# Three-layer adjacency-masked graph attention network with layer normalisation

A Trainium2 kernel in raw Bass, and a series of changes to it. Each change is traced through the code, then its result is given.

The kernel runs 3 phases of 32 steps; a step handles two 128-row tiles, each holding two 64-node graphs, while all 64 tiles stay in `rows`. For each tile ScalarE builds `source`, TensorE transposes it, and ScalarE and Vector split the result into high and low parts in `node_t`, which feed the left, right and self projections and the scores. Masked exponentials pass through `edge`, `edge3`, `edge_block` and `edge_bank` into `attn_t`; `weigh` applies them to `side_parts`, and Vector adds the scaled self term and normalises `context`. GpSimd computes low parts, triangle masks and reciprocal square roots, and the sync engine issues the DMAs. Every engine has its own software-pipelined `body`, and counting semaphores alone order the engines.

## The inputs

The reference program's inputs, by name, type and shape:

~~~text
x: float32 [128, 64, 384]
adj: float32 [128, 64, 64]
L0_gnn_Wl: float32 [2, 384, 384]
L0_gnn_bl: float32 [2, 384]
L0_gnn_Ws: float32 [2, 384, 384]
L0_gnn_bs: float32 [2, 384]
L0_gnn_Wr: float32 [2, 384, 384]
L0_gnn_br: float32 [2, 384]
L0_gnn_ln_w: float32 [2, 384]
L0_gnn_ln_b: float32 [2, 384]
L1_gnn_W_left: float32 [384, 384]
L1_gnn_b_left: float32 [384]
L1_gnn_W_self: float32 [384, 384]
L1_gnn_b_self: float32 [384]
L1_gnn_W_right: float32 [384, 384]
L1_gnn_b_right: float32 [384]
L1_gnn_gamma: float32 [384]
L1_gnn_beta: float32 [384]
~~~

## The kernel

This version passes the check below.

~~~python
import concourse.bass as bass
from concourse import mybir
from contextlib import ExitStack
F32 = mybir.dt.float32
F32R = mybir.dt.float32r
ALU = mybir.AluOpType
ACT = mybir.ActivationFunctionType
AX = mybir.AxisListType
P = 128
NODES = 64
D = 384
CH = D // P
TILES = 64
PAIRS = TILES // 2
PHASES = 3
STEPS = PHASES * PAIRS
SCALE = float(D) ** -0.5
LN_EPS = 1e-5
GNN_EPS = 1e-12
GUARD = 1e-10
HI, LO = 0, 1
LEFT, RIGHT, SELF = 0, 1, 2
ROW_GAMMA, ROW_BETA, ROW_LEFT, ROW_RIGHT, ROW_SELF = range(5)
PIECES = 3 * CH + 1
HALVES = (slice(0, NODES), slice(NODES, P))
class Step:
    def __init__(self, phase, half, parity):
        self.half, self.parity = half, parity
        self.n = 2 * half + parity
        self.phase = self.n // PAIRS if isinstance(half, int) else phase
        self.g = self.n - PAIRS * self.phase
        self.normal = self.n - (PAIRS if self.phase == 2 else 0)
    def ahead(self, k):
        parity = self.parity + k
        return Step(self.phase, self.half + parity // 2, parity % 2)
    def exists(self):
        return not isinstance(self.n, int) or 0 <= self.n < STEPS
    def tile(self, k):
        return 2 * self.n + k
    def slot(self, k):
        return bass.ds(2 * self.g + k, 1)
def at_least(eng, sem, value):
    if not isinstance(value, int) or value > 0:
        eng.wait_ge(sem, value)
def walk(eng, body):
    for phase in range(PHASES):
        first, last = phase * PAIRS // 2, (phase + 1) * PAIRS // 2 - 1
        body(Step(phase, first, 0))
        body(Step(phase, first, 1))
        with eng.Fori(first + 1, last) as half:
            body(Step(phase, half, 0))
            body(Step(phase, half, 1))
        body(Step(phase, last, 0))
        body(Step(phase, last, 1))
def adj_gnn_program(nc, x, adj, weights, vectors, identity, triangles, out):
    x_pairs = x.rearrange("(g k p) d -> g p k d", k=2, p=P)
    out_pairs = out.rearrange("(g k p) d -> g p k d", k=2, p=P)
    ctx = ExitStack()
    with ctx:
        def sb(name, shape, dt=F32):
            return ctx.enter_context(nc.sbuf_tensor(name, shape, dt))
        def bank(name):
            return ctx.enter_context(nc.psum_tensor(name, [P, 512], F32))
        def sem(name):
            return ctx.enter_context(nc.semaphore(name))
        rows = sb("rows", [P, TILES, D])
        weight = sb("weight", [P, 2, 3, CH, 2, D], F32R)
        piece = sb("piece", [P, 2, D])
        vector_rows = sb("vector_rows", [P, 4, D])
        self_bias = sb("self_bias", [P, 2, D], F32R)
        one_64th = sb("one_64th", [P, P], F32R)
        ident = sb("ident", [P, P])
        tri = sb("tri", [P, 3, NODES])
        source = sb("source", [P, 2, D])
        node_t = sb("node_t", [P, 2, 2, CH, 2, P], F32R)
        side_rows = sb("side_rows", [P, 2, D])
        side_parts = sb("side_parts", [P, 2, 2, D], F32R)
        cross = sb("cross", [P, 2, NODES])
        score = sb("score", [P, 2, NODES])
        prob = sb("prob", [P, 2, NODES])
        edge = sb("edge", [P, 2, NODES])
        edge3 = sb("edge3", [P, 2, 3, NODES])
        edge_block = sb("edge_block", [P, 2, 2, P])
        attn_t = sb("attn_t", [P, 2, 2, 2, P], F32R)
        adj_in = sb("adj_in", [P, 2, 2, NODES])
        context = sb("context", [P, 2, D])
        io = sb("io", [P, 2, 2, D])
        row_max = sb("row_max", [P, 2])
        total = sb("total", [P, 2, 2])
        kept = sb("kept", [P, 2])
        diag = sb("diag", [P, 2, 2])
        den = sb("den", [P, 2])
        den_sq = sb("den_sq", [P, 2, 2])
        stats = sb("stats", [P, 2, 6])
        moments = sb("moments", [P, 2, 2])
        spread = sb("spread", [P, 2])
        rstd = sb("rstd", [P, 2])
        in_stats = sb("in_stats", [P, 2, 6])
        in_moments = sb("in_moments", [P, 2, 2])
        in_spread = sb("in_spread", [P, 2])
        in_rstd = sb("in_rstd", [P, 2])
        in_shift = sb("in_shift", [P, 2])
        scalars = sb("scalars", [P, 5])
        minus_half, ln_eps, gate = scalars[:, 0:2], scalars[:, 2:4], scalars[:, 4:5]
        side_bank = [bank("left_bank"), bank("right_bank")]
        self_bank = bank("self_bank")
        context_bank = bank("context_bank")
        node_bank = bank("node_bank")
        score_bank = bank("score_bank")
        edge_bank = bank("edge_bank")
        scores4 = score_bank[:, :].rearrange("p (k a j) -> p k a j", k=2, a=2)
        node_3 = node_bank[:, 0:D].rearrange("p (c r) -> p c r", c=CH)
        constants_in = sem("constants_in")
        piece_in = [sem("piece_in0"), sem("piece_in1")]
        side_rows_in = sem("side_rows_in")
        norm_rows_in = sem("norm_rows_in")
        x_in = [sem("x_in0"), sem("x_in1")]
        residual_in = [sem("residual_in0"), sem("residual_in1")]
        adj_arrived = [sem("adj_arrived0"), sem("adj_arrived1")]
        out_written = [sem("out_written0"), sem("out_written1")]
        consts_set = sem("consts_set")
        piece_hi = sem("piece_hi")
        piece_lo = sem("piece_lo")
        in_stats_done = sem("in_stats_done")
        in_stats_raw = sem("in_stats_raw")
        in_spread_done = sem("in_spread_done")
        in_rstd_done = sem("in_rstd_done")
        in_shift_done = sem("in_shift_done")
        source_ready = sem("source_ready")
        node_moved = sem("node_moved")
        node_hi = sem("node_hi")
        node_lo = sem("node_lo")
        scored = sem("scored")
        cross_copied = sem("cross_copied")
        score_summed = sem("score_summed")
        max_done = sem("max_done")
        shift_done = sem("shift_done")
        exp_done = sem("exp_done")
        edge_done = sem("edge_done")
        edge3_done = sem("edge3_done")
        kept_done = sem("kept_done")
        diag_done = sem("diag_done")
        den_done = sem("den_done")
        den_sq_done = sem("den_sq_done")
        blocks_placed = sem("blocks_placed")
        edges_moved = sem("edges_moved")
        attn_hi = sem("attn_hi")
        attn_lo = sem("attn_lo")
        side_product = [sem("left_product"), sem("right_product")]
        side_biased = [sem("left_biased"), sem("right_biased")]
        side_hi = [sem("left_hi"), sem("right_hi")]
        side_lo = [sem("left_lo"), sem("right_lo")]
        self_product = sem("self_product")
        self_scaled = sem("self_scaled")
        context_product = sem("context_product")
        context_done = sem("context_done")
        stats_done = sem("stats_done")
        moments_done = sem("moments_done")
        spread_done = sem("spread_done")
        rstd_done = sem("rstd_done")
        centred = sem("centred")
        normed = sem("normed")
        post_done = sem("post_done")
        block = ctx.enter_context(nc.Block())
        @block.sync
        def _(sp):
            def load_x(s):
                at_least(sp, in_stats_done, 2 * s.n - 2)
                sp.dma_start(rows[:, bass.ds(2 * s.g, 2), :],
                             x_pairs[bass.ds(s.g, 1)].rearrange("g p k d -> p (g k) d")).then_inc(x_in[s.parity], 16)
            def load_residual(s):
                at_least(sp, post_done, s.tile(0) - 2)
                sp.dma_start(io[:, s.parity], x_pairs[bass.ds(s.g, 1)].rearrange("g p k d -> p (g k) d"))\
                  .then_inc(residual_in[s.parity], 16)
            def load_adj(s):
                at_least(sp, edge_done, s.n - 1)
                sp.dma_start(adj_in[:, s.parity], adj[:, bass.ds(2 * s.g, 2), :]).then_inc(adj_arrived[s.parity], 16)
            def load_piece(phase, i):
                n = phase * PIECES + i
                at_least(sp, piece_lo, n - 1)
                src = weights[phase, i] if i < 3 * CH else vectors[phase, ROW_SELF].partition_broadcast(P)
                sp.dma_start(piece[:, n % 2], src).then_inc(piece_in[n % 2], 16)
            def load_side_rows(phase):
                for side in (LEFT, RIGHT):
                    at_least(sp, side_biased[side], 2 * PAIRS * phase)
                    sp.dma_start(vector_rows[:, ROW_LEFT + side], vectors[phase, ROW_LEFT + side].partition_broadcast(P))\
                      .then_inc(side_rows_in, 16)
            def load_norm_rows(phase):
                at_least(sp, post_done, 2 * PAIRS * phase)
                for v in (ROW_GAMMA, ROW_BETA):
                    sp.dma_start(vector_rows[:, v], vectors[phase, v].partition_broadcast(P)).then_inc(norm_rows_in, 16)
            def store(s):
                at_least(sp, post_done, s.tile(2))
                sp.dma_start(out_pairs[bass.ds(s.g, 1)].rearrange("g p k d -> p (g k) d"), io[:, s.parity])\
                  .then_inc(out_written[s.parity], 16)
            def body(s):
                prev, nxt, after = s.ahead(-1), s.ahead(1), s.ahead(2)
                if isinstance(s.n, int) and s.g == 0 and s.phase > 0:
                    load_side_rows(s.phase)
                if after.exists() and after.phase == 0:
                    load_x(after)
                if after.exists():
                    load_adj(after)
                if nxt.exists() and nxt.phase == 1:
                    load_residual(nxt)
                if isinstance(s.n, int) and s.g == 0 and s.phase > 0:
                    load_norm_rows(s.phase)
                if prev.exists() and prev.phase == 2:
                    store(prev)
                if isinstance(s.n, int) and s.g >= PAIRS - 2 and s.phase + 1 < PHASES:
                    for i in range(PIECES // 2):
                        load_piece(s.phase + 1, (s.g - PAIRS + 2) * (PIECES // 2) + i)
            load_x(Step(0, 0, 0))
            sp.dma_start(ident[:, :], identity).then_inc(constants_in, 16)
            load_piece(0, 0)
            load_adj(Step(0, 0, 0))
            sp.dma_start(tri[:, :, :], triangles).then_inc(constants_in, 16)
            load_piece(0, 1)
            load_x(Step(0, 0, 1))
            load_side_rows(0)
            load_adj(Step(0, 0, 1))
            for i in range(2, PIECES):
                load_piece(0, i)
            load_norm_rows(0)
            walk(sp, body)
            store(Step(2, STEPS // 2 - 1, 1))
            for parity in range(2):
                sp.wait_ge(out_written[parity], 16 * PAIRS // 2)
        @block.tensor
        def _(pe):
            def transpose_nodes(s, k):
                pe.wait_ge(source_ready, s.tile(k) + 1)
                at_least(pe, node_lo, s.tile(k))
                for c in range(CH):
                    mm = nc.tensor.transpose(node_bank[:, c * P:(c + 1) * P], source[:, k, c * P:(c + 1) * P], ident[:, :])
                mm.then_inc(node_moved, 1)
            def scores(s):
                pe.wait_ge(node_hi, s.tile(2))
                pe.wait_ge(node_lo, s.tile(2))
                at_least(pe, score_summed, 2 * s.n)
                for k in range(2):
                    for c in range(CH):
                        t = node_t[:, s.parity, k, c].rearrange("p a r -> p (a r)")
                        nc.tensor.matmul(score_bank[:, k * 256:(k + 1) * 256], t[:, 0:P], t,
                                         start=(c == 0), stop=False, skip_group_check=True)
                        mm = nc.tensor.matmul(score_bank[:, k * 256:k * 256 + P], t[:, P:2 * P], t[:, 0:P],
                                              start=False, stop=(c == CH - 1), skip_group_check=True)
                mm.then_inc(scored, 1)
            def transpose_edges(s):
                pe.wait_ge(blocks_placed, 2 * s.n + 2)
                at_least(pe, attn_lo, s.n)
                for k in range(2):
                    for ul in range(2):
                        at = (2 * k + ul) * P
                        mm = nc.tensor.transpose(edge_bank[:, at:at + P], edge_block[:, k, ul], ident[:, :])
                mm.then_inc(edges_moved, 1)
            def project(s, k, w, bank, done):
                for c in range(CH):
                    for a, b in ((HI, HI), (HI, LO), (LO, HI)):
                        last = w != SELF and (c, a) == (CH - 1, LO)
                        mm = nc.tensor.matmul(bank[:, 0:D], node_t[:, s.parity, k, c, a], weight[:, s.phase % 2, w, c, b],
                                              start=(c == 0 and a == b), stop=last)
                if w == SELF:
                    mm = nc.tensor.matmul(bank[:, 0:D], one_64th[:, :], self_bias[:, s.phase % 2], start=False, stop=True)
                mm.then_inc(done, 1)
            def project_side(s, k, side):
                if side == LEFT:
                    pe.wait_ge(node_hi, s.tile(k) + 1)
                    pe.wait_ge(node_lo, s.tile(k) + 1)
                at_least(pe, side_biased[side], s.tile(k))
                project(s, k, side, side_bank[side], side_product[side])
            def project_self(s, k):
                at_least(pe, self_scaled, s.tile(k))
                project(s, k, SELF, self_bank, self_product)
            def weigh(s, k):
                pe.wait_ge(attn_hi, s.n + 1)
                pe.wait_ge(attn_lo, s.n + 1)
                at_least(pe, context_done, s.tile(k))
                for side in (LEFT, RIGHT):
                    pe.wait_ge(side_hi[side], s.tile(k) + 1)
                    pe.wait_ge(side_lo[side], s.tile(k) + 1)
                    for a, b in ((HI, HI), (HI, LO), (LO, HI)):
                        mm = nc.tensor.matmul(context_bank[:, 0:D], attn_t[:, a, k, side], side_parts[:, side, b],
                                              start=(side == LEFT and a == b), stop=(side == RIGHT and a == LO))
                mm.then_inc(context_product, 1)
            def body(s):
                prev, nxt = s.ahead(-1), s.ahead(1)
                if isinstance(s.n, int) and s.g == 0:
                    pe.wait_ge(piece_lo, (s.phase + 1) * PIECES)
                project_side(s, 0, LEFT)
                if prev.exists():
                    weigh(prev, 1)
                if nxt.exists():
                    transpose_nodes(nxt, 0)
                project_side(s, 0, RIGHT)
                transpose_edges(s)
                if nxt.exists():
                    transpose_nodes(nxt, 1)
                project_self(s, 0)
                project_side(s, 1, LEFT)
                weigh(s, 0)
                if nxt.exists():
                    scores(nxt)
                project_side(s, 1, RIGHT)
                project_self(s, 1)
            pe.wait_ge(constants_in, 32)
            pe.wait_ge(consts_set, 1)
            start = Step(0, 0, 0)
            transpose_nodes(start, 0)
            transpose_nodes(start, 1)
            scores(start)
            walk(pe, body)
            weigh(Step(2, STEPS // 2 - 1, 1), 1)
        @block.scalar
        def _(act):
            def fill_source(s, k):
                at_least(act, node_moved, s.tile(k) - 1)
                if s.phase == 1:
                    nc.scalar.activation(source[:, k:k + 1], rows[:, s.slot(k)], ACT.Copy).then_inc(source_ready, 1)
                else:
                    act.wait_ge(in_shift_done, s.normal + 1)
                    nc.scalar.activation(source[:, k:k + 1], rows[:, s.slot(k)], ACT.Identity, bias=in_shift[:, k:k + 1],
                                         scale=in_rstd[:, k:k + 1]).then_inc(source_ready, 1)
            def split_nodes(s, k):
                act.wait_ge(node_moved, s.tile(k) + 1)
                nc.scalar.activation(node_t[:, s.parity, k, :, HI], node_3, ACT.Relu).then_inc(node_hi, 1)
            def copy_cross(s):
                act.wait_ge(scored, s.n + 1)
                at_least(act, score_summed, 2 * s.n)
                for h, half in enumerate(HALVES):
                    nc.scalar.activation(cross[half], scores4[half, :, 1, h * NODES:(h + 1) * NODES], ACT.Copy)\
                      .then_inc(cross_copied, 1)
            def exponentials(s):
                act.wait_ge(shift_done, s.n + 1)
                at_least(act, edge_done, s.n)
                for k in range(2):
                    nc.scalar.activation(prob[:, k], score[:, k], ACT.Exp, scale=SCALE,
                                         accum_out=total[:, s.parity, k:k + 1]).then_inc(exp_done, 1)
            def place_blocks(s):
                act.wait_ge(edge3_done, s.n + 1)
                at_least(act, edges_moved, s.n)
                for h, half in enumerate(HALVES):
                    nc.scalar.activation(edge_block[half, :, :, h * NODES:(h + 1) * NODES], edge3[half, :, 0:2], ACT.Copy)\
                      .then_inc(blocks_placed, 1)
            def split_edges(s):
                act.wait_ge(edges_moved, s.n + 1)
                nc.scalar.activation(attn_t[:, HI].rearrange("p k u r -> p (k u r)"), edge_bank[:, :], ACT.Copy).then_inc(attn_hi, 1)
            def split_side(s, k, side):
                act.wait_ge(side_biased[side], s.tile(k) + 1)
                at_least(act, context_product, s.tile(k))
                nc.scalar.activation(side_parts[:, side, HI], side_rows[:, side], ACT.Copy).then_inc(side_hi[side], 1)
            def scale_self(s, k):
                act.wait_ge(self_product, s.tile(k) + 1)
                act.wait_ge(diag_done, s.n + 1)
                at_least(act, post_done, s.tile(k) - 1)
                nc.scalar.activation(context[:, k], self_bank[:, 0:D], ACT.Identity,
                                     scale=diag[:, s.parity, k:k + 1]).then_inc(self_scaled, 1)
            def split_piece(phase, i):
                n = phase * PIECES + i
                act.wait_ge(piece_in[n % 2], 16 * (n // 2 + 1))
                to = weight[:, phase % 2, i // CH, i % CH, HI] if i < 3 * CH else self_bias[:, phase % 2]
                nc.scalar.activation(to, piece[:, n % 2], ACT.Copy).then_inc(piece_hi, 1)
            def body(s):
                prev, nxt, after = s.ahead(-1), s.ahead(1), s.ahead(2)
                if prev.exists():
                    scale_self(prev, 1)
                place_blocks(s)
                split_side(s, 0, LEFT)
                if nxt.exists():
                    split_nodes(nxt, 0)
                split_edges(s)
                split_side(s, 0, RIGHT)
                if nxt.exists():
                    split_nodes(nxt, 1)
                scale_self(s, 0)
                split_side(s, 1, LEFT)
                if nxt.exists():
                    copy_cross(nxt)
                    exponentials(nxt)
                split_side(s, 1, RIGHT)
                if after.exists():
                    fill_source(after, 0)
                    fill_source(after, 1)
                if isinstance(s.n, int) and s.g >= PAIRS - 2 and s.phase + 1 < PHASES:
                    for i in range(PIECES // 2):
                        split_piece(s.phase + 1, (s.g - PAIRS + 2) * (PIECES // 2) + i)
            start = Step(0, 0, 0)
            fill_source(start, 0)
            fill_source(start, 1)
            act.wait_ge(consts_set, 1)
            split_nodes(start, 0)
            split_nodes(start, 1)
            split_piece(0, 0)
            split_piece(0, 1)
            copy_cross(start)
            exponentials(start)
            for i in range(2, PIECES):
                split_piece(0, i)
            fill_source(start.ahead(1), 0)
            fill_source(start.ahead(1), 1)
            walk(act, body)
            scale_self(Step(2, STEPS // 2 - 1, 1), 1)
        @block.vector
        def _(dve):
            def input_stats(s, k):
                if s.phase == 0:
                    dve.wait_ge(x_in[s.parity], 16 * (s.half + 1))
                at_least(dve, in_rstd_done, s.normal)
                nc.vector.bn_stats(in_stats[:, k], rows[:, s.slot(k)]).then_inc(in_stats_raw, 1)
                dve.wait_ge(in_stats_raw, 2 * s.normal + k + 1)
                nc.vector.memset(gate[:, :], 0.0)
                nc.vector.bn_aggr(in_moments[:, k], in_stats[:, k]).then_inc(in_stats_done, 1)
            def input_shift(s):
                dve.wait_ge(in_rstd_done, s.normal + 1)
                at_least(dve, source_ready, s.tile(0))
                nc.vector.scalar_tensor_tensor(in_shift[:, :], in_moments[:, :, 0], -1.0, in_rstd[:, :],
                                               ALU.mult, ALU.mult).then_inc(in_shift_done, 1)
            def split_nodes(s, k):
                dve.wait_ge(node_hi, s.tile(k) + 1)
                nc.vector.scalar_tensor_tensor(node_t[:, s.parity, k, :, LO], node_3, 0.0,
                                               node_t[:, s.parity, k, :, HI].bitcast(F32),
                                               ALU.max, ALU.subtract).then_inc(node_lo, 1)
            def shift_scores(s):
                dve.wait_ge(cross_copied, 2 * s.n + 2)
                at_least(dve, exp_done, 2 * s.n)
                for h, half in enumerate(HALVES):
                    nc.vector.tensor_tensor(score[half], scores4[half, :, 0, h * NODES:(h + 1) * NODES], cross[half],
                                            ALU.add).then_inc(score_summed, 1)
                dve.wait_ge(score_summed, 2 * s.n + 2)
                nc.vector.tensor_reduce(row_max[:, :], score[:, :, :], op=ALU.max, axis=AX.X).then_inc(max_done, 1)
                dve.wait_ge(max_done, s.n + 1)
                nc.vector.tensor_tensor(score[:, :, :], score[:, :, :],
                                        row_max[:, :].unsqueeze(2).to_broadcast([P, 2, NODES]),
                                        ALU.subtract).then_inc(shift_done, 1)
            def edges(s):
                dve.wait_ge(exp_done, 2 * s.n + 2)
                dve.wait_ge(adj_arrived[s.parity], 16 * (s.half + 1))
                at_least(dve, edge3_done, s.n)
                nc.vector.tensor_tensor(edge[:, :, :], prob[:, :, :], adj_in[:, s.parity], ALU.mult).then_inc(edge_done, 1)
                dve.wait_ge(edge_done, s.n + 1)
                nc.vector.tensor_reduce(kept[:, :], edge[:, :, :], op=ALU.add, axis=AX.X).then_inc(kept_done, 1)
                dve.wait_ge(kept_done, s.n + 1)
                nc.vector.scalar_tensor_tensor(den[:, :], total[:, s.parity], GUARD, kept[:, :],
                                               ALU.mult, ALU.add).then_inc(den_done, 1)
            def diagonal(s):
                dve.wait_ge(edge3_done, s.n + 1)
                nc.vector.tensor_reduce(diag[:, s.parity], edge3[:, :, 2], op=ALU.add, axis=AX.X).then_inc(diag_done, 1)
                dve.wait_ge(den_done, s.n + 1)
                nc.vector.tensor_tensor(den_sq[:, s.parity], den[:, :], den[:, :], ALU.mult).then_inc(den_sq_done, 1)
            def split_edges(s):
                dve.wait_ge(attn_hi, s.n + 1)
                nc.vector.tensor_tensor(attn_t[:, LO].rearrange("p k u r -> p (k u r)"), edge_bank[:, :],
                                        attn_t[:, HI].rearrange("p k u r -> p (k u r)").bitcast(F32),
                                        ALU.subtract).then_inc(attn_lo, 1)
            def add_bias(s, k, side):
                dve.wait_ge(side_product[side], s.tile(k) + 1)
                at_least(dve, side_lo[side], s.tile(k))
                if isinstance(s.n, int) and s.g == 0:
                    dve.wait_ge(side_rows_in, 32 * (s.phase + 1))
                nc.vector.tensor_tensor(side_rows[:, side], side_bank[side][:, 0:D], vector_rows[:, ROW_LEFT + side],
                                        ALU.add).then_inc(side_biased[side], 1)
            def sum_context(s, k):
                dve.wait_ge(context_product, s.tile(k) + 1)
                dve.wait_ge(self_scaled, s.tile(k) + 1)
                nc.vector.tensor_tensor(context[:, k], context_bank[:, 0:D], context[:, k], ALU.add).then_inc(context_done, 1)
                dve.wait_ge(context_done, s.tile(k) + 1)
                nc.vector.bn_stats(stats[:, k], context[:, k]).then_inc(stats_done, 1)
                dve.wait_ge(stats_done, s.tile(k) + 1)
                nc.vector.memset(gate[:, :], 0.0)
                nc.vector.bn_aggr(moments[:, k], stats[:, k]).then_inc(moments_done, 1)
            def spreads(s):
                dve.wait_ge(moments_done, s.tile(2))
                dve.wait_ge(den_sq_done, s.n + 1)
                nc.vector.scalar_tensor_tensor(spread[:, :], den_sq[:, s.parity], GNN_EPS, moments[:, :, 1],
                                               ALU.mult, ALU.add).then_inc(spread_done, 1)
            def centre(s, k):
                if isinstance(s.n, int) and s.g == 0:
                    dve.wait_ge(norm_rows_in, 32 * (s.phase + 1))
                dve.wait_ge(moments_done, s.tile(k) + 1)
                nc.vector.scalar_tensor_tensor(context[:, k], context[:, k], moments[:, k, 0:1], vector_rows[:, ROW_GAMMA],
                                               ALU.subtract, ALU.mult).then_inc(centred, 1)
            def norm(s, k):
                dve.wait_ge(rstd_done, s.n + 1)
                dve.wait_ge(centred, s.tile(k) + 1)
                to, done = (rows[:, s.slot(k)], post_done) if s.phase == 0 else (context[:, k:k + 1], normed)
                nc.vector.scalar_tensor_tensor(to, context[:, k:k + 1], rstd[:, k:k + 1], vector_rows[:, ROW_BETA:ROW_BETA + 1],
                                               ALU.mult, ALU.add).then_inc(done, 1)
            def residual(s, k):
                dve.wait_ge(normed, s.tile(k) + 1 - 2 * PAIRS)
                if s.phase == 1:
                    dve.wait_ge(residual_in[s.parity], 16 * (s.half + 1 - PAIRS // 2))
                    other, to = io[:, s.parity, k:k + 1], rows[:, s.slot(k)]
                else:
                    at_least(dve, out_written[s.parity], 16 * (s.half - PAIRS))
                    other, to = rows[:, s.slot(k)], io[:, s.parity, k:k + 1]
                nc.vector.scalar_tensor_tensor(to, context[:, k:k + 1], 0.0, other, ALU.max, ALU.add).then_inc(post_done, 1)
            def body(s):
                prev, nxt, after = s.ahead(-1), s.ahead(1), s.ahead(2)
                normal = after.exists() and after.phase != 1
                add_bias(s, 0, LEFT)
                if prev.exists():
                    sum_context(prev, 1)
                    spreads(prev)
                    centre(prev, 0)
                if nxt.exists():
                    split_nodes(nxt, 0)
                diagonal(s)
                if prev.exists():
                    centre(prev, 1)
                add_bias(s, 0, RIGHT)
                if prev.exists():
                    norm(prev, 0)
                split_edges(s)
                if nxt.exists():
                    split_nodes(nxt, 1)
                if prev.exists():
                    norm(prev, 1)
                    if prev.phase > 0:
                        residual(prev, 0)
                        residual(prev, 1)
                if normal:
                    input_stats(after, 0)
                add_bias(s, 1, LEFT)
                if normal:
                    input_stats(after, 1)
                sum_context(s, 0)
                if nxt.exists():
                    shift_scores(nxt)
                add_bias(s, 1, RIGHT)
                if nxt.exists():
                    edges(nxt)
                if normal:
                    input_shift(after)
            start = Step(0, 0, 0)
            nc.vector.memset(edge_block[:, :, :, :], 0.0)
            nc.vector.memset(minus_half[:, :], -0.5)
            nc.vector.memset(ln_eps[:, :], LN_EPS)
            nc.vector.memset(one_64th[:, :].bitcast(F32), 1.0 / 64).then_inc(consts_set, 1)
            input_stats(start, 0)
            input_stats(start, 1)
            input_shift(start)
            split_nodes(start, 0)
            split_nodes(start, 1)
            shift_scores(start)
            edges(start)
            for k in range(2):
                input_stats(start.ahead(1), k)
            input_shift(start.ahead(1))
            walk(dve, body)
            final = Step(2, STEPS // 2 - 1, 1)
            sum_context(final, 1)
            spreads(final)
            for k in range(2):
                centre(final, k)
                norm(final, k)
                residual(final, k)
        @block.gpsimd
        def _(pool):
            def input_rstd(s):
                pool.wait_ge(in_stats_done, 2 * s.normal + 2)
                at_least(pool, source_ready, s.tile(0))
                nc.gpsimd.tensor_tensor(in_spread[:, :], in_moments[:, :, 1], ln_eps[:, :], ALU.add).then_inc(in_spread_done, 1)
                pool.wait_ge(in_spread_done, s.normal + 1)
                nc.gpsimd.tensor_tensor(in_rstd[:, :], in_spread[:, :], minus_half[:, :], ALU.pow).then_inc(in_rstd_done, 1)
            def output_rstd(s):
                pool.wait_ge(spread_done, s.n + 1)
                nc.gpsimd.tensor_tensor(rstd[:, :], spread[:, :], minus_half[:, :], ALU.pow).then_inc(rstd_done, 1)
            def split_side(s, k, side):
                pool.wait_ge(side_hi[side], s.tile(k) + 1)
                nc.gpsimd.tensor_tensor(side_parts[:, side, LO], side_rows[:, side], side_parts[:, side, HI].bitcast(F32),
                                        ALU.subtract).then_inc(side_lo[side], 1)
            def triangles_of(s):
                pool.wait_ge(edge_done, s.n + 1)
                at_least(pool, blocks_placed, 2 * s.n)
                at_least(pool, diag_done, s.n)
                nc.gpsimd.tensor_tensor(edge3[:, :, :, :], edge[:, :, :].unsqueeze(2).to_broadcast([P, 2, 3, NODES]),
                                        tri[:, :, :].unsqueeze(1).to_broadcast([P, 2, 3, NODES]), ALU.mult).then_inc(edge3_done, 1)
            def split_piece(phase, i):
                n = phase * PIECES + i
                pool.wait_ge(piece_hi, n + 1)
                if i < 3 * CH:
                    to, hi, raw = weight[:, phase % 2, i // CH, i % CH, LO], weight[:, phase % 2, i // CH, i % CH, HI], piece[:, n % 2]
                else:
                    low = HALVES[1]
                    to, hi, raw = self_bias[low, phase % 2], self_bias[low, phase % 2], piece[low, n % 2]
                if i == 3 * CH:
                    pool.wait_ge(piece_lo, n)
                nc.gpsimd.tensor_tensor(to, raw, hi.bitcast(F32), ALU.subtract).then_inc(piece_lo, 1)
                if i == 3 * CH:
                    pool.wait_ge(piece_lo, n + 1)
            def body(s):
                prev, nxt, after = s.ahead(-1), s.ahead(1), s.ahead(2)
                split_side(s, 0, LEFT)
                if prev.exists():
                    output_rstd(prev)
                split_side(s, 0, RIGHT)
                split_side(s, 1, LEFT)
                if after.exists() and after.phase != 1:
                    input_rstd(after)
                split_side(s, 1, RIGHT)
                if nxt.exists():
                    triangles_of(nxt)
                if isinstance(s.n, int) and s.g >= PAIRS - 2 and s.phase + 1 < PHASES:
                    for i in range(PIECES // 2):
                        split_piece(s.phase + 1, (s.g - PAIRS + 2) * (PIECES // 2) + i)
            pool.wait_ge(constants_in, 32)
            pool.wait_ge(consts_set, 1)
            start = Step(0, 0, 0)
            input_rstd(start)
            split_piece(0, 0)
            split_piece(0, 1)
            triangles_of(start)
            for i in range(2, PIECES):
                split_piece(0, i)
            input_rstd(start.ahead(1))
            walk(pool, body)
            output_rstd(Step(2, STEPS // 2 - 1, 1))
def kernel(**inputs):
    import numpy as np
    import concourse.bacc as bacc
    from concourse.bass_utils import run_bass_kernel_spmd
    given = {name: np.asarray(value) for name, value in inputs.items()}
    def layer(kind, name):
        return [given["L0_gnn_" + kind[0]][0], given["L0_gnn_" + kind[0]][1], given["L1_gnn_" + kind[1]]][name]
    matrices = [[layer(kind, n) for kind in (("Wl", "W_left"), ("Wr", "W_right"), ("Ws", "W_self"))] for n in range(PHASES)]
    rows = [[layer(kind, n) for kind in (("ln_w", "gamma"), ("ln_b", "beta"), ("bl", "b_left"), ("br", "b_right"), ("bs", "b_self"))]
            for n in range(PHASES)]
    below = np.tril(np.ones((NODES, NODES), np.float32), -1)
    triangles = np.stack([below.T, below, np.eye(NODES, dtype=np.float32)], axis=1)
    arrays = {
        "x": np.ascontiguousarray(given["x"].reshape(TILES * P, D)),
        "adj": np.ascontiguousarray(given["adj"].reshape(TILES, P, NODES).transpose(1, 0, 2)),
        "weights": np.ascontiguousarray(np.stack([np.stack([m.T.reshape(CH, P, D) for m in ms]) for ms in matrices])
                                        .reshape(PHASES, 3 * CH, P, D)),
        "vectors": np.ascontiguousarray(np.stack([np.stack(r) for r in rows])),
        "identity": np.eye(P, dtype=np.float32),
        "triangles": np.concatenate([triangles, triangles]),
    }
    nc = bacc.Bacc("TRN2", target_bir_lowering=False, num_devices=1)
    aps = [nc.dram_tensor(name, a.shape, mybir.dt.from_np(a.dtype), kind="ExternalInput").ap() for name, a in arrays.items()]
    out = nc.dram_tensor("out", (TILES * P, D), F32, kind="ExternalOutput").ap()
    adj_gnn_program(nc, *aps, out)
    result = run_bass_kernel_spmd(nc, [arrays], core_ids=[0])
    return result.results[0]["out"].reshape(TILES * P // NODES, NODES, D)
~~~

## The check

Each version is built for the chip and then run in the instruction-level simulator with its race detector on. The run must end, and the outputs must be finite and agree with the reference within bounds. A version can fail by a data race (a PSUM bank conflict among them), a semaphore race, a deadlock, NaN or inf, wrong values, a read of memory that it has not written, or a refusal by the build. The simulator fills memory that was never written with NaN and refuses most reads of bytes that still belong to an earlier tile.

## Change 1, to the kernel above

~~~diff
--- before.py
+++ after.py
@@ -543,6 +543,7 @@
             split_nodes(start, 1)
             shift_scores(start)
             edges(start)
+            diagonal(start)
             for k in range(2):
                 input_stats(start.ahead(1), k)
             input_shift(start.ahead(1))
@@ -590,16 +591,16 @@
                     pool.wait_ge(piece_lo, n + 1)
             def body(s):
                 prev, nxt, after = s.ahead(-1), s.ahead(1), s.ahead(2)
-                split_side(s, 0, LEFT)
                 if prev.exists():
                     output_rstd(prev)
+                split_side(s, 0, LEFT)
                 split_side(s, 0, RIGHT)
+                if nxt.exists():
+                    triangles_of(nxt)
                 split_side(s, 1, LEFT)
                 if after.exists() and after.phase != 1:
                     input_rstd(after)
                 split_side(s, 1, RIGHT)
-                if nxt.exists():
-                    triangles_of(nxt)
                 if isinstance(s.n, int) and s.g >= PAIRS - 2 and s.phase + 1 < PHASES:
                     for i in range(PIECES // 2):
                         split_piece(s.phase + 1, (s.g - PAIRS + 2) * (PIECES // 2) + i)
~~~

The change adds `diagonal(start)` to the Vector prologue and, in the GpSimd body, moves `output_rstd(prev)` ahead of `split_side(s, 0, LEFT)` and `triangles_of(nxt)` ahead of `split_side(s, 1, LEFT)`. Two things are to be checked: whether every read of `diag` and rewrite of `edge3` follows the matching `diagonal` whatever count `diag_done` holds, and whether `edges(nxt)` needs nothing that GpSimd issues after `triangles_of(nxt)`.

`diagonal(start)` takes `diag_done` to 1 and `diagonal(s)` stays in the Vector body, so after body n the count is n + 2. `at_least(pool, diag_done, s.n)` and `act.wait_ge(diag_done, s.n + 1)` are now met a step early. `scale_self(s, 0)` also stands behind ScalarE's `split_side(s, 0, RIGHT)`, whose `side_biased` comes from `add_bias(s, 0, RIGHT)`, queued after `diagonal(s)`. `triangles_of(nxt)` also waits for `edge_done` from `edges(nxt)`, queued after `diagonal(s)` too. The Trainium skill's PSUM page calls VectorE's queue strict FIFO, so both orders hold. The repeat in step 0 reads unchanged `edge3` and `den`, and the prologue's later `in_stats_raw` waits order its writes behind those of the first call. `den_sq_done` also runs one ahead, but `spreads` waits for `moments_done` too, raised by `bn_aggr` calls queued after that step's `diagonal`.

Ahead of `edges(nxt)` stand `add_bias(s, 1, LEFT)`, `sum_context(s, 0)`, `shift_scores(nxt)` and `add_bias(s, 1, RIGHT)`. They need `side_lo` at `s.tile(1)` on both sides, which GpSimd's two `split_side(s, 0, ...)` calls supply before `triangles_of(nxt)`. `input_stats(after, k)` needs the last `input_rstd` before `input_rstd(after)`, issued in an earlier body or the prologue. `output_rstd(prev)` needs `spreads(prev)`, fed by splits of body `prev`. Nothing waits on a later GpSimd call.

Verdict: it passes the check.

Result: the version passed the check.

## Change 2, on top of change 1

~~~diff
--- before.py
+++ after.py
@@ -284,25 +284,24 @@
                                               start=(side == LEFT and a == b), stop=(side == RIGHT and a == LO))
                 mm.then_inc(context_product, 1)
             def body(s):
-                prev, nxt = s.ahead(-1), s.ahead(1)
+                nxt = s.ahead(1)
                 if isinstance(s.n, int) and s.g == 0:
                     pe.wait_ge(piece_lo, (s.phase + 1) * PIECES)
                 project_side(s, 0, LEFT)
-                if prev.exists():
-                    weigh(prev, 1)
+                transpose_edges(s)
                 if nxt.exists():
                     transpose_nodes(nxt, 0)
                 project_side(s, 0, RIGHT)
-                transpose_edges(s)
                 if nxt.exists():
                     transpose_nodes(nxt, 1)
                 project_self(s, 0)
+                weigh(s, 0)
+                if nxt.exists():
+                    scores(nxt)
                 project_side(s, 1, LEFT)
-                weigh(s, 0)
-                if nxt.exists():
-                    scores(nxt)
                 project_side(s, 1, RIGHT)
                 project_self(s, 1)
+                weigh(s, 1)
             pe.wait_ge(constants_in, 32)
             pe.wait_ge(consts_set, 1)
             start = Step(0, 0, 0)
@@ -310,7 +309,6 @@
             transpose_nodes(start, 1)
             scores(start)
             walk(pe, body)
-            weigh(Step(2, STEPS // 2 - 1, 1), 1)
         @block.scalar
         def _(act):
             def fill_source(s, k):
@@ -347,7 +345,6 @@
                 nc.scalar.activation(attn_t[:, HI].rearrange("p k u r -> p (k u r)"), edge_bank[:, :], ACT.Copy).then_inc(attn_hi, 1)
             def split_side(s, k, side):
                 act.wait_ge(side_biased[side], s.tile(k) + 1)
-                at_least(act, context_product, s.tile(k))
                 nc.scalar.activation(side_parts[:, side, HI], side_rows[:, side], ACT.Copy).then_inc(side_hi[side], 1)
             def scale_self(s, k):
                 act.wait_ge(self_product, s.tile(k) + 1)
@@ -361,25 +358,26 @@
                 to = weight[:, phase % 2, i // CH, i % CH, HI] if i < 3 * CH else self_bias[:, phase % 2]
                 nc.scalar.activation(to, piece[:, n % 2], ACT.Copy).then_inc(piece_hi, 1)
             def body(s):
-                prev, nxt, after = s.ahead(-1), s.ahead(1), s.ahead(2)
-                if prev.exists():
-                    scale_self(prev, 1)
-                place_blocks(s)
+                nxt, after = s.ahead(1), s.ahead(2)
                 split_side(s, 0, LEFT)
+                split_edges(s)
                 if nxt.exists():
                     split_nodes(nxt, 0)
-                split_edges(s)
                 split_side(s, 0, RIGHT)
                 if nxt.exists():
                     split_nodes(nxt, 1)
                 scale_self(s, 0)
-                split_side(s, 1, LEFT)
                 if nxt.exists():
                     copy_cross(nxt)
                     exponentials(nxt)
+                split_side(s, 1, LEFT)
+                if nxt.exists():
+                    place_blocks(nxt)
                 split_side(s, 1, RIGHT)
                 if after.exists():
                     fill_source(after, 0)
+                scale_self(s, 1)
+                if after.exists():
                     fill_source(after, 1)
                 if isinstance(s.n, int) and s.g >= PAIRS - 2 and s.phase + 1 < PHASES:
                     for i in range(PIECES // 2):
@@ -394,12 +392,12 @@
             split_piece(0, 1)
             copy_cross(start)
             exponentials(start)
+            place_blocks(start)
             for i in range(2, PIECES):
                 split_piece(0, i)
             fill_source(start.ahead(1), 0)
             fill_source(start.ahead(1), 1)
             walk(act, body)
-            scale_self(Step(2, STEPS // 2 - 1, 1), 1)
         @block.vector
         def _(dve):
             def input_stats(s, k):
@@ -496,40 +494,40 @@
                 nc.vector.scalar_tensor_tensor(to, context[:, k:k + 1], 0.0, other, ALU.max, ALU.add).then_inc(post_done, 1)
             def body(s):
                 prev, nxt, after = s.ahead(-1), s.ahead(1), s.ahead(2)
-                normal = after.exists() and after.phase != 1
-                add_bias(s, 0, LEFT)
                 if prev.exists():
                     sum_context(prev, 1)
                     spreads(prev)
+                add_bias(s, 0, LEFT)
+                split_edges(s)
+                if nxt.exists():
+                    split_nodes(nxt, 0)
+                if prev.exists():
                     centre(prev, 0)
-                if nxt.exists():
-                    split_nodes(nxt, 0)
-                diagonal(s)
-                if prev.exists():
-                    centre(prev, 1)
                 add_bias(s, 0, RIGHT)
+                if nxt.exists():
+                    split_nodes(nxt, 1)
                 if prev.exists():
                     norm(prev, 0)
-                split_edges(s)
-                if nxt.exists():
-                    split_nodes(nxt, 1)
-                if prev.exists():
-                    norm(prev, 1)
                     if prev.phase > 0:
                         residual(prev, 0)
-                        residual(prev, 1)
-                if normal:
+                    centre(prev, 1)
+                    norm(prev, 1)
+                sum_context(s, 0)
+                if nxt.exists():
+                    shift_scores(nxt)
+                if after.exists() and after.phase != 1:
                     input_stats(after, 0)
                 add_bias(s, 1, LEFT)
-                if normal:
+                if nxt.exists():
+                    edges(nxt)
+                if after.exists() and after.phase != 1:
                     input_stats(after, 1)
-                sum_context(s, 0)
-                if nxt.exists():
-                    shift_scores(nxt)
+                if prev.exists() and prev.phase > 0:
+                    residual(prev, 1)
                 add_bias(s, 1, RIGHT)
                 if nxt.exists():
-                    edges(nxt)
-                if normal:
+                    diagonal(nxt)
+                if after.exists() and after.phase != 1:
                     input_shift(after)
             start = Step(0, 0, 0)
             nc.vector.memset(edge_block[:, :, :, :], 0.0)
~~~

The change reorders the TensorE, ScalarE and Vector bodies, moving `weigh`, `scale_self`, `place_blocks` and `diagonal` between steps, and drops the `context_product` wait from ScalarE's `split_side`. Two things are to be checked: whether `side_biased` alone implies that the previous tile's `weigh` has finished reading `side_parts`, and whether the new engine orders around `place_blocks(nxt)`, `triangles_of(nxt)` and `diagonal(nxt)` contain no circular wait.

ScalarE's `split_side(s, k, side)` rewrites `side_parts[:, side, HI]`, last read by the preceding tile's `weigh`, and waits for `side_biased[side]` at `s.tile(k) + 1`. Vector puts `sum_context(prev, 1)` before both `add_bias(s, 0, ...)` calls and `sum_context(s, 0)` before both `add_bias(s, 1, ...)` calls. `sum_context` holds the queue on `dve.wait_ge(context_product, s.tile(k) + 1)`, raised by the last matmul of that `weigh`. Each `side_biased` count therefore follows the read; GpSimd's `LO` write follows through `side_hi`.

`edges(nxt)` needs `exponentials(nxt)`, which ScalarE issues before `place_blocks(nxt)`, and `add_bias(s, 1, LEFT)`, whose product follows `weigh(s, 0)` and `scores(nxt)` on TensorE. From GpSimd's current body, these and the Vector calls queued ahead of `edges(nxt)` need `output_rstd(prev)` and tile 0's splits, all issued ahead of `triangles_of(nxt)`. `triangles_of(nxt)` adds `blocks_placed` 2(n + 1) and `diag_done` n + 1, both reached in the preceding body or the prologue. `place_blocks(nxt)` and `diagonal(nxt)` then wait for its `edge3_done`. The `add_bias(s, 1, RIGHT)` between needs `split_side(s, 0, RIGHT)`, also earlier. The waits form no circle.

Verdict: it passes the check.

Result: the version passed the check.

## Change 3, on top of change 2

~~~diff
--- before.py
+++ after.py
@@ -494,16 +494,21 @@
                 nc.vector.scalar_tensor_tensor(to, context[:, k:k + 1], 0.0, other, ALU.max, ALU.add).then_inc(post_done, 1)
             def body(s):
                 prev, nxt, after = s.ahead(-1), s.ahead(1), s.ahead(2)
+                normal = after.exists() and after.phase != 1
+                add_bias(s, 0, LEFT)
                 if prev.exists():
                     sum_context(prev, 1)
                     spreads(prev)
-                add_bias(s, 0, LEFT)
+                    centre(prev, 0)
+                if nxt.exists():
+                    split_nodes(nxt, 0)
+                diagonal(s)
+                if prev.exists():
+                    centre(prev, 1)
+                add_bias(s, 0, RIGHT)
+                if prev.exists():
+                    norm(prev, 0)
                 split_edges(s)
-                if nxt.exists():
-                    split_nodes(nxt, 0)
-                if prev.exists():
-                    centre(prev, 0)
-                add_bias(s, 0, RIGHT)
                 if nxt.exists():
                     split_nodes(nxt, 1)
                 if prev.exists():
~~~

The change replaces the opening of the Vector body with another order, which places calls to `diagonal(s)`, `centre(prev, 1)` and `norm(prev, 0)` ahead of an unchanged remainder. Two things are to be checked: whether each tile's `context` passes through `centre` and `norm` exactly once, and whether `diag_done`, `centred`, `normed` and `post_done` advance by the counts per step that their waiters assume.

`centre(prev, 1)` stands before `add_bias(s, 0, RIGHT)` and again in the kept remainder; `norm(prev, 0)` stands after that `add_bias` and again behind `split_nodes(nxt, 1)`. In step 1 `prev` is step 0 of phase 0, so both `norm(prev, 0)` calls write slot 0 of `rows`. The second waits for `rstd_done` 1 and `centred` 1, already true before the first. Between them Vector waits on `attn_hi` and `node_hi`. ScalarE's `split_nodes(nxt, 1)` follows its `split_side(s, 0, RIGHT)`, so `node_hi` vouches for Vector through `add_bias(s, 0, RIGHT)`, the instruction before the first `norm(prev, 0)`. No semaphore orders the two writes of `rows`: a data race.

In step 1 `centred` and `post_done` each gain 3 where waiters assume 2, and `diag_done` gains 2 instead of 1. The first `norm(prev, 0)` already gives the `post_done` of 1 that lets `scale_self(s, 0)` overwrite `context[:, 0]` under the second. The doubled `centre(prev, 1)` also corrupts `context[:, 1]`, but its repeat is queued behind the second `norm(prev, 0)`, so the clash on `rows` is met first.

Verdict: it fails with a data race.

Result: the version failed with a data race.

~~~text
RaceCondition: Single-core race (core 0)
WRITE(rows) without proper synchronization with prior op WRITE(rows) which is DVE instruction #71, but this WRITE is only synchronized with DVE instructions through #70.
Prior Instruction I-3840 : DVE TensorScalarPtr wait:S[centred]>=1 out=[dt.float32@rows_set:[[24576, 128], [1, 384]]] in=[dt.float32@context_set:[[768, 128], [1, 384]], dt.float32@rstd_set:[[2, 128], [1, 1]], dt.float32@vector_rows_set+384:[[1536, 128], [1, 384]]] op0=AluOpType.mult reverse0=False op1=AluOpType.add reverse1=False apply_transpose=False is_tensor_scalar_addr=False is_scalar_tensor_tensor=True is_tensor_tensor_scan=False negate_second_output=False  update:S[post_done]++1
[cut]
~~~

## Change 4, to the kernel above

~~~diff
--- before.py
+++ after.py
@@ -514,22 +514,27 @@
                 if nxt.exists():
                     split_nodes(nxt, 1)
                 if prev.exists():
-                    norm(prev, 1)
+                    norm(prev, 0)
                     if prev.phase > 0:
                         residual(prev, 0)
-                        residual(prev, 1)
-                if normal:
+                    centre(prev, 1)
+                    norm(prev, 1)
+                sum_context(s, 0)
+                if nxt.exists():
+                    shift_scores(nxt)
+                if after.exists() and after.phase != 1:
                     input_stats(after, 0)
                 add_bias(s, 1, LEFT)
-                if normal:
+                if nxt.exists():
+                    edges(nxt)
+                if after.exists() and after.phase != 1:
                     input_stats(after, 1)
-                sum_context(s, 0)
-                if nxt.exists():
-                    shift_scores(nxt)
+                if prev.exists() and prev.phase > 0:
+                    residual(prev, 1)
                 add_bias(s, 1, RIGHT)
                 if nxt.exists():
-                    edges(nxt)
-                if normal:
+                    diagonal(nxt)
+                if after.exists() and after.phase != 1:
                     input_shift(after)
             start = Step(0, 0, 0)
             nc.vector.memset(edge_block[:, :, :, :], 0.0)
~~~

The change rewrites the later part of the Vector body, putting `sum_context(s, 0)` and `shift_scores(nxt)` before `add_bias(s, 1, LEFT)` and adding `diagonal(nxt)` near the end. Two things are to be checked: whether ScalarE can reach `copy_cross(nxt)` without a `side_biased` increment that Vector issues after `shift_scores(nxt)`, and whether each tile's `context` passes through `centre` and `norm` exactly once.

ScalarE's body runs `scale_self(s, 0)`, then `split_side(s, 1, LEFT)`, then `copy_cross(nxt)`. In step 0 that split waits for `side_biased[LEFT]` at `s.tile(1) + 1`, which is 2. `add_bias(s, 0, LEFT)` gives the first count and `add_bias(s, 1, LEFT)` the second, and Vector now queues the latter behind `shift_scores(nxt)`. `shift_scores(nxt)` opens with `dve.wait_ge(cross_copied, 2 * s.n + 2)`, which is 4 for step 1; `copy_cross(start)` gave 2 and `copy_cross(nxt)` owes the rest. `sum_context(s, 0)` ahead of it does pass, since `weigh(s, 0)` needs tile 0's sides and `scale_self(s, 0)` precedes the split. So Vector stands at `cross_copied` 2 of 4, ScalarE stands at `side_biased[LEFT]` 1 of 2, and the missing increment is behind Vector's own wait. The circle closes in step 0.

`norm(prev, 0)` and `centre(prev, 1)` each appear twice in the new body, so tile 1's `context` is centred twice. These calls lie under `if prev.exists():`, false in step 0, so the deadlock is met first.

Verdict: it deadlocks.

Result: the version deadlocked.

~~~text
DeadlockException: Deadlock detected!
simulate(): machine quiescent with 24 timeline(s) still parked — deadlock:
  Core 0: DVE waits for ACT, ACT waits for DVE.
  The program has branches, so an instruction said to be still to come may never run.
  Core 0: DVE is stuck at I-3911 (E
~~~

## Change 5, to the kernel above

~~~diff
--- before.py
+++ after.py
@@ -284,12 +284,11 @@
                                               start=(side == LEFT and a == b), stop=(side == RIGHT and a == LO))
                 mm.then_inc(context_product, 1)
             def body(s):
-                prev, nxt = s.ahead(-1), s.ahead(1)
+                nxt = s.ahead(1)
                 if isinstance(s.n, int) and s.g == 0:
                     pe.wait_ge(piece_lo, (s.phase + 1) * PIECES)
                 project_side(s, 0, LEFT)
-                if prev.exists():
-                    weigh(prev, 1)
+                transpose_edges(s)
                 if nxt.exists():
                     transpose_nodes(nxt, 0)
                 project_side(s, 0, RIGHT)
~~~

The change edits the start of the TensorE body, putting `transpose_edges(s)` where `weigh(prev, 1)` stood after `project_side(s, 0, LEFT)` and leaving the lines below as they were. Two things are to be checked: whether `context_product` reaches every count that `sum_context(prev, 1)` waits for, and whether `edges_moved` rises once per step, with `edge_bank` left unwritten until both `split_edges` have read it.

With `weigh(prev, 1)` gone from the body, a step raises `context_product` once, in `weigh(s, 0)`. In step 1 `sum_context(prev, 1)` waits for 2 while the count is 1, and step 1's own `weigh(s, 0)` waits for `context_done` 2, which that `sum_context` owes. This circle belongs to step 1; step 0 has no `prev`.

`transpose_edges(s)` also remains after `project_side(s, 0, RIGHT)`, so each step runs it twice and adds 2 to `edges_moved`. In step 0 both calls need `blocks_placed` 2, which one `place_blocks(s)` supplies, and `at_least(pe, attn_lo, s.n)` with 0 emits no wait. ScalarE's `split_edges(s)` reads all 512 columns of `edge_bank` once `edges_moved` is 1, which the first call gives. Its preceding `split_nodes(nxt, 0)` vouches for TensorE only through `transpose_nodes(nxt, 0)`. TensorE's second set of four transposes into `edge_bank` is therefore unordered against that read. The Trainium skill's PSUM page says two engines in one bank and quadrant at once collide. The data race falls in step 0, ahead of the circle.

Verdict: it fails with a data race.

Result: the version failed with a data race.

~~~text
PsumBankConflict: PSUM bank conflict (core 0): Activation READ(edge_bank) and the earlier PE WRITE(edge_bank) both use PSUM bank 6, partitions 0-31, and nothing orders them: the earlier instruction is PE instruction #47 and engine Activation is only synchronized with PE instructions through #34. Two engines may not access one 2048-byte PSUM bank within the same 32-partition quadrant at the same time, reads included and whether or not their bytes overlap (here partitions 0-127 on PE and 0-127 on Activation): the bank is one single-ported RAM per partition and the hardware does not arbitrate. On trn2 the NEFF runs to completion and NRT reports TRAINIUM_NC_ERROR_TYPE_PSUM_COLLISION (NRT_EXEC_COMPLETED_WITH_ERR, code 1004), a colliding read can return corrupted data and a colliding Activation or DVE write is mostly dropped; measured for every pairing of a PE write, an Activation read or write and a DVE read or write in one block, clean across quadrants and across banks. Order the two with a semaphore wait, or put them on different banks. (neuron-cc's scheduler fences such pairs, in a pass concourse does not run; Tile serializes the accesses to each PSUM bank.)
[cut]
~~~
